# A change to a kernel

A Trainium2 kernel in Tile. Each change is traced through the code before it is run; then its result is given, and at the end why.

## The kernel

This version passes the check below. Parts that the changes do not touch are left out, as marked.

~~~python
import math
from contextlib import ExitStack
import concourse.bass as bass
import concourse.tile as tile
from concourse import mybir
from concourse._compat import with_exitstack
F32 = mybir.dt.float32
BF16 = mybir.dt.bfloat16
I32 = mybir.dt.int32
F32R = mybir.dt.float32r
AF = mybir.ActivationFunctionType
ALU = mybir.AluOpType
AX = mybir.AxisListType
PSUM = bass.MemoryType.PSUM
P = 128
H = 16
D = 8
# ... lines 18 to 49 left out
):
    nc = tc.nc
    B, S, E = x_in.shape
    NC = S // P
    NE, _, DFF = w1.shape
    NF = DFF // P
    TS = 512
    CAP = B * S + TS
    NT = 2 * B * S // TS + NE - 1
    ROW = E + 3
    I = w_gate.shape[0]
    SCALE = float(D) ** -0.5
    cp = ctx.enter_context(tc.tile_pool(name="const", bufs=1))
    cst = cp.tile([P, C_END], F32, name="cst")
    nc.sync.dma_start(out=cst, in_=consts)
    ident = cst[:, C_ID : C_ID + P]
    xs = []
# ... lines 67 to 74 stand in the diff
    nc.scalar.dma_start(out=bqk_sb, in_=bqk)
    bv_sb = cp.tile([E, 1], F32, name="bv_sb")
    nc.scalar.dma_start(out=bv_sb, in_=bv.rearrange("o e -> e o"))
    wproj_sb = cp.tile([E, E], F32, name="wproj_sb")
    nc.scalar.dma_start(out=wproj_sb, in_=wproj)
    bproj_sb = cp.tile([1, E], F32, name="bproj_sb")
    nc.scalar.dma_start(out=bproj_sb, in_=bproj)
    wg_sb = cp.tile([E, NE], F32, name="wg_sb")
    nc.gpsimd.dma_start(out=wg_sb, in_=wg)
    bg_bc = cp.tile([P, 1, NE], F32, name="bg_bc")
    nc.gpsimd.dma_start(out=bg_bc[:, 0, :], in_=bg.partition_broadcast(P))
# ... lines 86 to 88 left out
    IC = 4
    IP = I // IC
# ... lines 91 to 97 left out
    nc.vector.tensor_copy(
        mask_bf, cst[:, C_MQ : C_MQ + P].unsqueeze(1).to_broadcast([P, 2, P])
# ... lines 100 to 109 left out
    slots = cp.tile([P, B, 2, NC], I32, name="slots")
# ... lines 111 to 115 left out
    rev = cst[:, C_REV : C_REV + NE].unsqueeze(1)
    first = cp.tile([P, NE], F32, name="first")
    nc.vector.tensor_scalar(
        first, cst[:, C_REV : C_REV + NE], -float(CAP), float(NE * CAP), ALU.mult, ALU.add
    )
    free = cp.tile([P, NE], F32, name="free")
    nc.vector.tensor_copy(free, first)
    last = {}
    def in_order(ins, queue="pe", passing=False):
        if queue in last:
            tc.add_manual_dep(
                ins.ins, last[queue].name,
                mybir.DependencyInfo(
                    mybir.DependencyClass.NoSync, mybir.DependencyReason.DATA
                ),
                reason="in_order",
            )
        if not passing:
            last[queue] = ins.ins
        return ins
    class Lane:
        def __init__(self, engine, queue):
            self.engine, self.queue = engine, queue
        def __getattr__(self, name):
            f = getattr(self.engine, name)
            def call(*args, **kw):
                ins = f(*args, **kw)
                return in_order(ins, self.queue) if self.queue in strict else ins
# ... lines 144 to 149 stand in the diff
        def stats():
            t = pool.tile([P, NC, 6], F32, tag="ln_st", name="ln_st")
            for c in range(NC):
                vec.bn_stats(t[:, c, :], xb[:, c, :])
            st["t"] = t
        def moments():
            mv = pool.tile([P, NC, 2], F32, tag="ln_mv", name="ln_mv")
            for c in range(NC):
                vec.bn_aggr(mv[:, c, :], st["t"][:, c, :])
            ve = pool.tile([P, NC], F32, tag="ln_ve", name="ln_ve")
# ... lines 160 to 166 stand in the diff
                nm, st["mv"][:, :, 0], -1.0, st["rstd"], ALU.mult, ALU.mult
            )
            st["nm"] = nm
        def apply(part):
            if part == 0:
                st["to"] = (
                    pool.tile([P, NC, E], F32, tag="xn", name="xn") if xn is None else xn()
                )
            to = st["to"]
            for c in range(NC // 2 * part, NC // 2 * (part + 1)):
                act.activation(
                    to[:, c, 0:E], xb[:, c, :], AF.Identity,
# ... lines 179 to 185 stand in the diff
        mv = pool.tile([P, NC, 2], F32, tag="ln_mv", name="ln_mv")
        for c in range(NC):
            ins = nc.vector.bn_stats(st[:, c, :], xb[:, c, :])
            if turns:
                in_order(ins, queue="dve")
        for c in range(NC):
            nc.vector.bn_aggr(mv[:, c, :], st[:, c, :])
        ve = pool.tile([P, NC], F32, tag="ln_ve", name="ln_ve")
        nc.vector.tensor_scalar(ve, mv[:, :, 1], EPS, None, ALU.add)
        rstd = pool.tile([P, NC], F32, tag="ln_rstd", name="ln_rstd")
        in_order(nc.gpsimd.tensor_tensor(rstd, ve, mhalf, ALU.pow), queue="pool")
        nm = pool.tile([P, NC], F32, tag="ln_nm", name="ln_nm")
        nc.vector.tensor_scalar(nm, mv[:, :, 0], -1.0, None, ALU.mult)
        if xn is None:
            xn = pool.tile([P, NC, E], F32, tag="xn", name="xn")
        if by_act:
            nc.vector.tensor_tensor(nm, nm, rstd, ALU.mult)
            for c in range(NC):
                nc.scalar.activation(
                    xn[:, c, 0:E], xb[:, c, :], AF.Identity,
                    bias=nm[:, c : c + 1], scale=rstd[:, c : c + 1],
                )
            return xn
        for c in range(NC):
            ins = (by or nc.gpsimd).tensor_scalar(
                xn[:, c, 0:E],
                xb[:, c, :],
                nm[:, c : c + 1],
                rstd[:, c : c + 1],
                ALU.add,
                ALU.mult,
            )
            if by is None:
                in_order(ins, queue="pool")
        return xn
    def mm(out, lhsT, rhs, start=True, stop=True):
        return in_order(nc.tensor.matmul(out, lhsT, rhs, start=start, stop=stop))
    def turn_to(out, src):
        return in_order(nc.tensor.transpose(out, src, ident))
    def transposed(pool, psum, src, tag, copy):
        ps = psum("ps_t")
        for c in range(NC):
            turn_to(ps[:, c * P : (c + 1) * P], src[:, c, 0:P])
        dst = pool.tile([P, S], F32, tag=tag, name=tag)
        copy(dst, ps)
        return dst
    def table(name, shape, dtype=F32):
        return cp.tile(shape, dtype, name=name)
    steps = table("steps", [P, 1, NT], I32)
    nc.gpsimd.iota(steps, pattern=[[0, 1], [1, NT]], base=0, channel_multiplier=0)
# ... lines 236 to 240 left out
    held = table("held", [P, NE, 1])
# ... lines 242 to 263 left out
    def plan_tiles(pool):
# ... lines 265 to 280 left out
        vec.tensor_tensor(
            past, stept.to_broadcast(wide), sofar.unsqueeze(1).to_broadcast(wide), ALU.is_ge
        )
        vec.tensor_reduce(kth, past, AX.X, ALU.add)
        vec.tensor_tensor(
            past, past, level.rearrange("p k o -> p o k").to_broadcast(wide), ALU.mult
        )
        vec.tensor_reduce(spot, past, AX.X, ALU.add)
        vec.tensor_tensor(spot, stept, spot, ALU.subtract)
        wide = [P, NT, NE]
        vec.tensor_tensor(
            has[:, 0], owned.rearrange("p e o -> p o e").to_broadcast(wide),
            kth.to_broadcast(wide), ALU.is_gt,
        )
        v = summed(has, NE, lambda u, i, j: has[:, u, :, i:j])
        vec.tensor_tensor(has[:, v], has[:, v], spot.to_broadcast(wide), ALU.is_le)
        vec.tensor_reduce(who, has[:, v], AX.X, ALU.add)
        vec.tensor_scalar(code, who[:, :, 0], -1.0, float(NE), ALU.mult, ALU.add)
        vec.tensor_tensor(
            has[:, 1 - v], rev.to_broadcast(wide), code.unsqueeze(2).to_broadcast(wide),
# ... lines 301 to 303 left out
        vec.tensor_tensor(
            mine, has[:, 1 - v], held.rearrange("p e o -> p o e").to_broadcast(wide), ALU.mult
        )
        vec.tensor_reduce(spot, mine, AX.X, ALU.add)
        vec.tensor_scalar(spot, spot, -float(TS), 0.0, ALU.add, ALU.max)
        vec.tensor_scalar(kth, kth, float(TS), None, ALU.mult)
        vec.tensor_tensor(row, kth[:, :, 0], spot[:, :, 0], ALU.min)
        vec.scalar_tensor_tensor(row, who[:, :, 0], float(CAP), row, ALU.mult, ALU.add)
        vec.tensor_copy(plan[:, 0, :], row[0:1, :])
        vec.tensor_scalar(who, who, float(NE - 1), None, ALU.min)
        vec.tensor_copy(plan[:, 1, :], who[0:1, :, 0])
    def clear(e):
        nc.sync.dma_start(
# ... lines 317 to 323 stand in the diff
            t = pool.tile([P, 2 * NC, n], dtype, tag=tag, name=tag, bufs=1)
            return t[:, 0:M, :]
        def bc(t):
            return t.to_broadcast([P, M, NE])
        revs = rev.to_broadcast([P, M, NE])
        def rows_tile(u):
            st[u] = pool.tile([P, NC, ROW], F32, tag="xg", name="xg", bufs=3)
# ... lines 331 to 356 stand in the diff
            eq = small("g_eq")
            vec.tensor_tensor(eq, p, bc(m), ALU.is_equal)
            vec.tensor_tensor(eq, eq, revs, ALU.mult)
            st["m", k], st["eq"] = m, eq
        def placed(k):
            r = small(f"g_r{k}", 1)
            vec.tensor_reduce(r, st["eq"], AX.X, ALU.max)
            oh = small(f"g_oh{k}")
            vec.tensor_tensor(oh, revs, bc(r), ALU.is_equal)
            st["r", k], st["o", k] = r, oh
        def first_of_two():
            marked(st["lg"], 1)
            placed(1)
        def second_of_two():
# ... lines 371 to 378 stand in the diff
            vec.tensor_tensor(d, st["m", 2], st["m", 1], ALU.subtract)
            act.activation(d, d, AF.Exp)
            st["both"], st["d"] = t, d
        def place():
            t = st["both"]
            ps = for_dve("ps_n")[:, 0, 0 : (M + 1) * NE]
            mm(ps[:, 0 : M * NE], tri[:, 0, :], t.rearrange("p m e -> p (m e)"), stop=False)
            p3 = ps.rearrange("p (m e) -> p m e", e=NE)
            for m in range(M):
                n = max(M - 1 - m, 1)
                mm(
                    p3[:, m + 1 : m + 1 + n, :], tri[:, 1 if m + 1 < M else 2, :],
                    t[:, m : m + 1, :].to_broadcast([P, n, NE]),
# ... lines 392 to 394 left out
        def taken():
            p3 = st["p3"]
            pos = small("g_eq")
            vec.tensor_tensor(pos, p3[:, 0:M, :], free.unsqueeze(1).to_broadcast([P, M, NE]), ALU.add)
            vec.tensor_tensor(free, pos[:, M - 1, :], p3[:, M, :], ALU.add)
            st["pos"] = pos
        def slot(k):
            o = st["o", k]
            vec.tensor_tensor(o, o, st["pos"], ALU.mult)
            r = small(f"g_at{k}", 1)
            vec.tensor_reduce(r, o, AX.X, ALU.add)
            vec.tensor_copy(
                slots[:, b0 : b0 + NG, k - 1, :], r.rearrange("p (u c) o -> p u (c o)", u=NG)
            )
        def shares():
            d = st["d"]
            w = small("g_w", 1)
            vec.tensor_scalar(w, d, 1.0, None, ALU.add)
            vec.reciprocal(w, w)
            vec.tensor_tensor(d, d, w, ALU.mult)
            st["w"] = w
        def fill(u):
            w, d = st["w"], st["d"]
            at = slice(u * NC, (u + 1) * NC)
            to = st[u]
            vec.tensor_tensor(to[:, :, E + 1 : E + 2], w[:, at], d[:, at], ALU.subtract)
            vec.tensor_copy(to[:, :, E + 2 : E + 3], d[:, at])
            vec.tensor_copy(to[:, :, E : E + 1], st["r", 1][:, at])
        def send(u, k, c):
            ins = in_order(nc.gpsimd.indirect_dma_start(
                out=x_rows[:, :],
                out_offset=bass.IndirectOffsetOnAxis(
                    ap=slots[:, b0 + u, k, c : c + 1], axis=0
                ),
                in_=st[u][:, c, :],
                in_offset=None,
            ), queue="pool", passing=True)
# ... lines 432 to 446 stand in the diff
        actx = ExitStack()
        front = actx.enter_context(tc.tile_pool(name=f"attn{layer}", bufs=2))
        pool = front
        keep = actx.enter_context(tc.tile_pool(name=f"keep{layer}", bufs=1))
        dram = actx.enter_context(
            tc.tile_pool(name=f"dram{layer}", bufs=2, space=bass.MemoryType.DRAM)
        )
        ps_s = actx.enter_context(tc.tile_pool(name=f"ps_s{layer}", bufs=2, space=PSUM))
        ring = {}
        def own_ring():
            ps_c = actx.enter_context(tc.tile_pool(name=f"ps_c{layer}", bufs=4, space=PSUM))
            ring["act"] = lambda name: ps_c.tile([P, S], F32, tag="c", name=name)
        if causal:
            own_ring()
        NP = 8
        NHF = 4
        NQK = 4
        def for_dve(name):
            return ps_s.tile([P, 2, S], F32, tag="s", name=name)
        def for_act(name):
            return ring["act"](name)
        wp = keep.tile([E, 2, E], F32, name="wp")
        def weights_turned():
            for t in range(2):
                vec.tensor_copy(
                    wp[:, t, :].rearrange("e (j d p) -> e j d p", j=2, d=D),
                    w_sb[:, t * E : (t + 1) * E].rearrange("e (j p d) -> e j d p", j=2, d=D),
                )
        if causal:
            bp = keep.tile([E, 2], F32, name="bp")
            for j in range(2):
                nc.sync.dma_start(
                    out=bp[64 * j : 64 * (j + 1), :],
                    in_=bqk[64 * j : 64 * (j + 1), :].rearrange("(p d) t -> d p t", d=D),
# ... lines 481 to 492 stand in the diff
            vec.tensor_scalar(pat, pat, -1.0, None, ALU.mult)
        zrow = dram.tile([4, 1, NC, P], F32, name="zrow", tag="zrow", bufs=1)
        nc.sync.dma_start(
            out=zrow[:, 0], in_=zeros[0:4, :, 0:P].to_broadcast([4, NC, P])
        )
        qs, ks, vas = [], [], []
        def strips(n):
            q = keep.tile([P, NHF, S], F32R, name=f"q{n}")
            in_order(nc.gpsimd.memset(q.bitcast(F32), 0.0), queue="pool")
            k = keep.tile([P, NHF, S], F32R, name=f"k{n}")
            vec.tensor_copy(
                k.rearrange("p n s -> p (n s)"), pat.to_broadcast([P, NHF * S])
            )
            qs.append(q)
            ks.append(k)
        def value_columns(n):
            va = keep.tile([P, NC, H, 32], F32, name=f"va{n}")
            in_order(nc.gpsimd.memset(va, 0.0), queue="pool")
            in_order(nc.gpsimd.memset(va[:, :, :, D : D + 1], 1.0), queue="pool")
# ... lines 512 to 517 stand in the diff
            def norm():
                st["xn"] = layernorm(front, b, turns=True)
            def turn():
                st["xnT"] = transposed(front, for_act, st["xn"], "xnT", act.copy)
            def split(t):
                if causal:
                    if t == 0:
                        st["ps"] = for_dve("ps_qk")
                    ps = st["ps"][:, t, :]
                else:
                    ps = for_act("ps_qk")
                mm(ps, wp[:, t, :], st["xnT"])
                hi = front.tile([P, S], F32R, tag="hi", name=f"hi{t}")
                lo = front.tile([P, S], F32R, tag="lo", name=f"lo{t}")
                st["split", t] = ps, hi, lo
                if causal:
                    return
                full = front.tile([P, S], F32, tag="full", name=f"full{t}", bufs=1)
                nc.scalar.copy(full, ps)
                nc.scalar.copy(hi, ps)
                in_order(
                    nc.gpsimd.tensor_tensor(lo, full, hi.bitcast(F32), ALU.subtract),
                    queue="pool",
# ... lines 541 to 545 left out
            def low(t):
                ps, hi, lo = st["split", t]
                vec.scalar_tensor_tensor(
                    lo, ps, bp[:, t : t + 1], hi.bitcast(F32), ALU.add, ALU.subtract
                )
                parted(t)
            def parted(t):
                parts = []
                for u, part in enumerate(st["split", t][1:]):
                    d = dram.tile([P, S], F32, tag=f"d{t}{u}", name=f"d{t}{u}")
                    nc.sync.dma_start(out=d, in_=part.bitcast(F32))
                    parts.append(d.rearrange("(a p) n -> a p n", p=NP))
                st[t] = parts
            def spread(hf):
                n = (2 * b + hf) % NQK
                cols = slice(NHF * hf, NHF * (hf + 1))
                for dst, parts, order in ((qs[n], st[0], (0, 0, 1, 1)), (ks[n], st[1], (0, 1, 0, 1))):
                    for c in range(4):
                        ins = nc.sync.dma_start(
                            out=dst[c::D].bitcast(F32), in_=parts[order[c]][:, cols, :]
                        )
                if b < 2 and causal:
                    in_order(ins, queue="sp")
                nc.sync.dma_start(out=qs[n][SM::SM_STEP].bitcast(F32), in_=zrow.rearrange("l o c p -> l o (c p)").to_broadcast([4, NHF, S]))
# ... lines 570 to 600 stand in the diff
            )
        def strip(j):
            return slice(64 * j, 64 * (j + 1))
        def row_max(b, g, c, pairs):
            hv = halves[b, g // 2]
            n = (c + 1) * P if causal else S
            ps = for_dve("ps_max")
            p0 = 2 * (g % 2) + pairs[0]
            m = len(pairs)
            for u in range(m):
                for j in range(2):
                    r = strip(j)
                    mm(
                        ps[:, j, u * n : (u + 1) * n],
                        hv["q"][r, p0 + u, c * P : (c + 1) * P], hv["k"][r, p0 + u, 0:n],
                        start=u == 0, stop=not causal,
                    )
            s4 = ps[:, :, 0 : m * n].rearrange("p j (u n) -> p j u n", u=m)
            if causal:
                for j in range(2):
                    mm(s4[:, j, :, n - P : n], ident_bf, mask_bf[:, 0:m, :], start=False)
            in_order(
                nc.vector.tensor_reduce(hv["mx"][:, c, :, p0 : p0 + m], s4, AX.X, ALU.max),
                queue="dve",
            )
        def part_max(b, hf):
            hv = halves[b, hf]
            ml = front.tile([P, NC, 2, 2, NHF], F32R, tag="ml", name="ml")
            vec.tensor_copy(ml[:, :, :, 0, :], hv["mx"])
            vec.tensor_tensor(
                ml[:, :, :, 1, :], hv["mx"], ml[:, :, :, 0, :].bitcast(F32), ALU.subtract
            )
            hv["ml"] = ml
        def put_max(b, hf):
            hv = halves[b, hf]
            ml = hv.pop("ml")
            ps = for_act("ps_mx")
            flat = ml.rearrange("p c j l n -> p c (j l n)").bitcast(F32)
            R = 4 * NHF
            for c in range(NC):
                turn_to(ps[0:R, c * P : (c + 1) * P], flat[:, c, :])
# ... lines 642 to 647 left out
        def main_parts(b, g):
            hv = halves[b, g // 2]
            va = state[b]["va"]
            pts = {}
            acc = {}
            def score(kc, pairs):
# ... lines 654 to 665 left out
                for j, ps in enumerate(tiles):
                    pt = pool.tile([P, S], F32, tag="pt", name="pt", bufs=12)
                    act.activation(pt[:, 0 : m * n], ps[:, 0 : m * n], AF.Exp, scale=SCALE)
                    if causal:
                        head = pt[:, 0 : m * n].rearrange("p (u n) -> p u n", u=m)[:, :, 0:P]
                        in_order(
# ... lines 672 to 675 left out
                            queue="pool",
# ... lines 677 to 679 left out
            def attend(kc):
                if kc == 0:
                    acc[0] = for_act("ps_av")
                av = acc[0]
                q0 = kc * P if causal else 0
                for i in range(2):
                    for j in range(2):
                        s = 2 * j + i
                        mm(
                            av[32 * s : 32 * (s + 1), q0:S],
                            va[:, kc, NP * j + 2 * g + i, :],
                            pts.pop((kc, i, j)),
                            start=kc == 0, stop=kc == NC - 1,
                        )
            def leave():
                t = pool.tile([P, S], F32, tag="av_sb", name="av_sb")
                act.copy(t, acc.pop(0))
                return t
            return score, attend, leave
        def divide(b, g, t):
            st = state[b]
            if g == 0:
                st["at"] = pool.tile([P, NC, E], F32, tag="at", name="at")
            ps = for_dve("ps_d")[:, 0, :]
            for c in range(NC):
                cols = slice(c * P, (c + 1) * P)
                turn_to(ps[:, cols], t[:, cols])
            p3 = ps.rearrange("p (n k) -> p n k", k=32)
            rec = pool.tile([P, NC * 4, 1], F32, tag="rec", name="rec")
            vec.reciprocal(rec, p3[:, :, D : D + 1])
            at = st["at"].rearrange("p c (j n d) -> p (c j) (n d)", j=2, d=D)
            vec.tensor_tensor(
                at[:, :, 2 * D * g : 2 * D * (g + 1)].rearrange("p m (i d) -> p m i d", d=D),
                p3[:, :, 0:D].rearrange("p (m i) d -> p m i d", i=2),
                rec.rearrange("p (m i) o -> p m i o", i=2).to_broadcast([P, NC * 2, 2, D]),
                ALU.mult,
            )
        def turn_back(b):
            if causal:
                state[b]["aT"] = transposed(pool, for_act, state[b]["at"], "aT", act.copy)
        def finish(b):
            at = state[b]["at"]
# ... lines 722 to 732 stand in the diff
                ), queue="pool")
            del state[b]
        LEAD = 3
        G = 4
        groups = [(b, g) for b in range(B) for g in range(G)]
        def parts(blocks):
            return [(0, 1)] if causal and 2 * blocks * P <= S else [(0,), (1,)]
        def max_steps(n):
# ... lines 741 to 747 left out
        def max_done(n, step=None):
            if n < len(groups) and n % 2 == 1:
                at = groups[n][0], (n % G) // 2
                if step is None:
                    part_max(*at)
                    put_max(*at)
                else:
                    soon.setdefault(step, []).append(lambda: part_max(*at))
                    later.setdefault(step, []).append(lambda: put_max(*at))
        soon, later, last_of = {}, {}, {}
        ahead = {}
        if causal:
            pro = {b: prologue(b) for b in range(3)}
# ... lines 761 to 789 stand in the diff
                for fs in max_steps(n):
                    for f in fs:
                        f()
                if n == 2:
                    value_columns(2)
                    run(2, "stats", "moments")
                max_done(n)
            for b in range(2, B):
                if b not in pro:
# ... lines 799 to 808 stand in the diff
        else:
            for b in range(2, B):
                later.setdefault(NC * (G * b - 6) - 8, []).append(lambda b=b: collect(front, b))
            hooks = {}
            def between(i, part, f):
                def run(misc):
                    ring["act"] = misc
                    f()
                hooks.setdefault((i, part), []).append(run)
            def start(b, i):
                norm, turn, q, k, first, values, second = prologue(b)
                between(i, 2, lambda: collect(front, b))
                between(i + 3, 0, norm)
                for m, f in enumerate((turn, q, k, first)):
                    between(i + 4 + m // 2, 2 * (m % 2), f)
                return values, second
            for b in range(B):
                between(2 + 2 * b, 0, lambda b=b: places_back(front, b))
            between(0, 2, weights_turned)
            between(0, 2, pattern)
            for n in range(3):
                between(1 + n, 2, lambda n=n: strips(n))
            between(4, 2, lambda: value_columns(0))
            values, second = start(0, NE - 1)
            between(NE + 5, 0, values)
            between(NE + 5, 2, second)
# ... lines 835 to 839 left out
            values, second = start(1, 2 * NE - 1)
            moe(hooks)
            pool = actx.enter_context(tc.tile_pool(name="scores", bufs=2))
            keep = actx.enter_context(tc.tile_pool(name="keep", bufs=1))
            own_ring()
            value_columns(1)
            strips(3)
            value_columns(2)
            ahead[1], ahead[2] = values, second
        behind, left = [], []
        gate = {}
        def gate_after(b, step):
# ... lines 852 to 884 stand in the diff
                    if b == B - 2:
# ... lines 886 to 892 stand in the diff
        for n, (b, g) in enumerate(groups):
            nxt = n + LEAD
            if not causal and nxt % G == 1 and nxt // G + 1 < B:
                *first, second = prologue(nxt // G + 1)
                for m, f in enumerate(first):
                    ahead[NC * n + m] = f
                ahead[NC * (n + 2)] = second
            steps = max_steps(nxt)
            score, attend, leave = main_parts(b, g)
            for kc in range(NC):
                now = NC * n + kc
                maxima = steps.pop(0) if steps else []
                scores = [lambda u=u: score(kc, u) for u in parts(NC - kc)]
                for f in soon.pop(now, []):
                    f()
                if maxima:
                    maxima.pop(0)()
                scores.pop(0)()
                if now in ahead:
                    ahead.pop(now)()
                if kc == 2 and left:
                    bb, gg, t = left.pop(0)
# ... lines 915 to 923 stand in the diff
                    f()
                for f in last_of.pop(now, []):
                    f()
                while behind:
                    behind.pop(0)()
                behind.append(lambda kc=kc, f=attend: f(kc))
            behind.append(lambda b=b, g=g, f=leave: left.append((b, g, f())))
            max_done(nxt, NC * (n + 1))
        while behind:
            behind.pop(0)()
        for bb, gg, t in left:
            divide(bb, gg, t)
            if gg == G - 1:
                turn_back(bb)
                finish(bb)
                if causal:
                    gate_after(bb, NC * len(groups))
        for step in sorted({*soon, *later, *last_of}):
            for when in (soon, later, last_of):
# ... lines 943 to 947 left out
    def quantized(pool, src, parts, n, dst, width=None, bufs=None):
# ... lines 949 to 959 left out
        nc.vector.tensor_reduce(mx, blocks(src), AX.X, ALU.max, apply_absolute_value=True)
        sc = small("q_sc")
        nc.vector.tensor_scalar(sc, mx, 1.0 / 6.0, 1e-12, ALU.mult, ALU.max)
# ... lines 963 to 979 left out
    def places_back(pool, b):
# ... lines 981 to 1022 left out
        at = pool.tile(few, F32, tag="pb_at", name="pb_at", bufs=1)
# ... lines 1024 to 1039 left out
    def moe(hooks):
# ... lines 1041 to 1047 left out
        tiles = {}
        def load(i):
            at = nc.sync.value_load(
# ... lines 1051 to 1108 left out
        def ffn_weights():
            parts_ = {}
            def lead(name, w):
                raw = pool.tile([IP, IC, E], F32, tag="raw_w", name="raw_w", bufs=1)
# ... lines 1113 to 1130 left out
            def trail():
                raw = pool.tile([E, I], F32, tag="raw_w", name="raw_d", bufs=1)
# ... lines 1133 to 1172 left out
    def gated_ffn():
        fctx = ExitStack()
        pool = fctx.enter_context(tc.tile_pool(name="ffn", bufs=2))
        ps_g = fctx.enter_context(tc.tile_pool(name="ps_gu", bufs=2, space=PSUM))
        ps_m = fctx.enter_context(tc.tile_pool(name="ps_mf", bufs=3, space=PSUM))
        ps_o = fctx.enter_context(tc.tile_pool(name="ps_of", bufs=1, space=PSUM))
        def misc(name):
            return ps_m.tile([P, S], F32, tag="m", name=name)
        st = {}
        def enter(b):
            xn = layernorm(pool, b, by_act=True)
# ... lines 1184 to 1190 left out
        def hidden(b):
            xqT = transposed(pool, misc, st[b], "xqT", nc.scalar.copy)
            h = pool.tile([P, NC, I], F32, tag="hid", name="hid", bufs=3)
            for c in range(NC):
                cols = slice(c * P, (c + 1) * P)
# ... lines 1196 to 1205 left out
        def leave(b):
# ... lines 1207 to 1214 left out
            for c in range(NC):
                cols = slice(c * P, (c + 1) * P)
# ... lines 1217 to 1221 left out
            xf = xs[b].rearrange("p c e -> p (c e)")
# ... lines 1223 to 1250 left out
def kernel(**inputs):
# ... lines 1252 to 1256 left out
    E = x.shape[-1]
# ... lines 1258 to 1282 left out
    for name, a in host.items():
        a = np.ascontiguousarray(a)
        arrays[f"in_{name}_dram"] = a
        args.append(
            nc.dram_tensor(
# ... lines 1288 to 1290 left out
    args.append(nc.dram_tensor("out_0_dram", x.shape, F32, kind="ExternalOutput").ap())
# ... lines 1292 to 1295 left out
~~~

## The check

Each version is built for the chip and then run in the instruction-level simulator with its race detector on. The run must end, and the outputs must be finite and agree with the reference within bounds. A version can fail by a data race, a semaphore race, a deadlock, NaN or inf, wrong values, a read of memory that it has not written, or a refusal by the build. The simulator fills memory that was never written with NaN and refuses most reads of bytes that still belong to an earlier tile. Tile gives a tile its slot at its first write; tiles of one tag take their slots in the order in which the code first writes them, while other ready work may be reordered; a deadlock over slots is found when the kernel is built.

## Change 1, to the kernel above

~~~diff
--- before.py
+++ after.py
@@ -67,8 +67,7 @@
     xs = [cp.tile([P, NC, E], F32, name=f"x{b}") for b in range(B)]
     def fetch(b):
         return nc.sync.dma_start(out=xs[b], in_=x_in[b].rearrange("(c p) e -> p c e", p=P))
-    for b in range(2):
-        fetch(b)
+    fetch(0)
     wqkv_sb = cp.tile([E, 3 * E], F32, name="wqkv_sb")
     nc.scalar.dma_start(out=wqkv_sb, in_=wqkv)
     bqk_sb = cp.tile([E, 2], F32, name="bqk_sb")
@@ -144,6 +143,7 @@
             return call
     strict = set()
     vec, act = Lane(nc.vector, "dve"), Lane(nc.scalar, "act")
+    gps = Lane(nc.gpsimd, "pool")
     def layernorm_steps(pool, b, xn=None):
         xb = xs[b]
         st = {}
@@ -160,7 +160,23 @@
             vec.tensor_scalar(ve, mv[:, :, 1], EPS, None, ALU.add)
             rstd = pool.tile([P, NC], F32, tag="ln_rstd", name="ln_rstd")
             in_order(nc.gpsimd.tensor_tensor(rstd, ve, mhalf, ALU.pow), queue="pool")
-            st["mv"], st["rstd"] = mv, rstd
+            st["mv"], st["rstd"], st["ve"] = mv, rstd, ve
+        def spread_of(tag):
+            std = pool.tile([P, NC], F32, tag=tag, name=tag)
+            in_order(nc.gpsimd.tensor_tensor(std, st["ve"], st["rstd"], ALU.mult), queue="pool")
+            st["std"] = std
+        def negate():
+            nm = pool.tile([P, NC], F32, tag="ln_nm", name="ln_nm")
+            vec.tensor_scalar(nm, st["mv"][:, :, 0], -1.0, None, ALU.mult)
+            st["nm"] = nm
+        def apply_all():
+            to = pool.tile([P, NC, E], F32, tag="xn", name="xn")
+            for c in range(NC):
+                in_order(nc.gpsimd.tensor_scalar(
+                    to[:, c, :], xb[:, c, :], st["nm"][:, c : c + 1], st["rstd"][:, c : c + 1],
+                    ALU.add, ALU.mult,
+                ), queue="pool")
+            st["to"] = to
         def shift():
             nm = pool.tile([P, NC], F32, tag="ln_nm", name="ln_nm")
             vec.scalar_tensor_tensor(
@@ -179,7 +195,10 @@
                     bias=st["nm"][:, c : c + 1], scale=st["rstd"][:, c : c + 1],
                 )
             return to
-        return stats, moments, shift, lambda: apply(0), lambda: apply(1)
+        return dict(
+            stats=stats, moments=moments, shift=shift, apply0=lambda: apply(0),
+            apply1=lambda: apply(1), spread_of=spread_of, negate=negate, apply_all=apply_all,
+        ), st
     def layernorm(pool, b, xn=None, by_act=False, by=None, turns=False):
         xb = xs[b]
         st = pool.tile([P, NC, 6], F32, tag="ln_st", name="ln_st")
@@ -317,7 +336,7 @@
             out=rows_of(x_rows, slice(e * CAP, e * CAP + TS)),
             in_=zeros.to_broadcast([P, TS // P, ROW]),
         )
-    def gate_steps(pool, for_act, for_dve, b0, NG):
+    def gate_steps(pool, for_dve, b0, NG, bias_gate):
         M = NG * NC
         st = {}
         def small(tag, n=NE, dtype=F32):
@@ -331,26 +350,13 @@
             return st[u]
         def norm(u):
             return layernorm_steps(pool, b0 + u, lambda: rows_tile(u))
-        def turned(u):
-            st["xnT"] = transposed(pool, for_act, st[u], "xnT", act.copy)
-        def logits(u, part):
-            xnT = st["xnT"]
-            if u == 0 and part == 0:
+        def logits(u, lane, rstd, raw):
+            if u == 0:
                 st["lg"] = small("g_lg")
-            if part == 0:
-                st["ps"] = for_dve("ps_g")[:, 0, 0 : NC * NE]
-            for c in range(NC // 2 * part, NC // 2 * (part + 1)):
-                mm(
-                    st["ps"][:, c * NE : (c + 1) * NE], xnT[:, c * P : (c + 1) * P], wg_sb,
-                    start=c == 0, stop=c == NC - 1,
-                )
-        def logits_out(u):
-            vec.tensor_tensor(
-                st["lg"][:, u * NC : (u + 1) * NC, :],
-                st.pop("ps").rearrange("p (c e) -> p c e", e=NE),
-                bg_bc.to_broadcast([P, NC, NE]),
-                ALU.add,
-            )
+            lg = st["lg"][:, u * NC : (u + 1) * NC, :]
+            lane.tensor_tensor(lg, raw, bias_gate.to_broadcast([P, NC, NE]), ALU.add)
+            lane.tensor_tensor(lg, lg, rstd.unsqueeze(2).to_broadcast([P, NC, NE]), ALU.mult)
+            lane.tensor_tensor(lg, lg, bg_bc.to_broadcast([P, NC, NE]), ALU.add)
         def marked(p, k):
             m = small(f"g_m{k}", 1)
             vec.tensor_reduce(m, p, AX.X, ALU.max)
@@ -371,8 +377,9 @@
             lg = st["lg"]
             vec.scalar_tensor_tensor(lg, st["o", 1], MASKED, lg, ALU.mult, ALU.add)
             marked(lg, 2)
+        def second_placed():
+            placed(2)
         def both():
-            placed(2)
             t = small("g_both", dtype=BF16)
             vec.tensor_tensor(t, st["o", 1], st["o", 2], ALU.add)
             d = small("g_d", 1)
@@ -432,15 +439,15 @@
             tc.declare_no_dep(ins.ins, group="sent", reason="other rows")
             tc.add_to_no_dep_group("sent", ins.ins)
         return dict(
-            norm=norm, turned=turned, logits=logits, logits_out=logits_out, send=send,
-            first_of_two=first_of_two, second_of_two=second_of_two, both=both, place=place,
+            norm=norm, logits=logits, send=send, first_of_two=first_of_two,
+            second_of_two=second_of_two, second_placed=second_placed, both=both, place=place,
             taken=taken, slot=slot, shares=shares, fill=fill,
         )
     SM, SM_STEP = 4, 32
     def attention(layer):
         causal = layer == 0
         if causal:
-            strict.update(("dve", "act"))
+            strict.update(("dve", "act", "pool"))
         else:
             strict.clear()
         w_sb = wqkv_sb if causal else w1q_sb
@@ -481,12 +488,37 @@
                 )
             bv_bc = keep.tile([E, P], F32, name="bv_bc")
             b_bc = keep.tile([P, 1, E], F32, name="b_bc")
-            def bias_rows():
+            EG = E + NE
+            wv = keep.tile([E, EG], F32, name="wv")
+            wo = keep.tile([E, EG], F32, name="wo")
+            bias_gate = keep.tile([P, 1, NE], F32, name="bias_gate")
+            def turned_square(src, name):
+                ps = for_dve("ps_w")[:, 0, 0:P]
+                turn_to(ps, src)
+                t = front.tile([P, S], F32, tag="av_sb", name=name)[:, 0:P]
+                vec.tensor_copy(t, ps)
+                return t
+            def gate_weights():
+                mean = front.tile([P, S], F32, tag="av_sb", name="mean")[:, 0:P]
+                vec.memset(mean, 1.0 / E)
+                ps = for_dve("ps_w")[:, 0, 0:NE]
+                mm(ps, mean, wg_sb)
+                vec.tensor_tensor(wv[:, E:EG], wg_sb, ps, ALU.subtract)
+                vec.tensor_copy(wv[:, 0:E], w_sb[:, 2 * E : 3 * E])
+            def projection_weights():
                 vec.tensor_copy(bv_bc, bv_sb.to_broadcast([E, P]))
                 ps = for_dve("ps_b")[:, 0, 0:P]
                 mm(ps, bv_bc, wproj_sb, stop=False)
                 mm(ps, ones, bproj_sb, start=False)
                 vec.tensor_copy(b_bc[:, 0, :], ps)
+                vec.tensor_copy(wo[:, 0:E], wproj_sb)
+                for lhs, to in (
+                    (turned_square(wproj_sb, "wprojT"), wo[:, E:EG]),
+                    (turned_square(b_bc[:, 0, :], "b_T"), bias_gate[:, 0, :]),
+                ):
+                    ps = for_dve("ps_w")[:, 0, 0:NE]
+                    mm(ps, lhs, wv[:, E:EG])
+                    vec.tensor_copy(to, ps)
         pat = keep.tile([P, 1], F32, name="pat")
         def pattern():
             vec.tensor_reduce(pat, ident[:, SM::SM_STEP], AX.X, ALU.add)
@@ -512,6 +544,7 @@
             vas.append(va)
         NV = 3
         state = {}
+        raws = {}
         halves = {}
         def prologue(b):
             st = {}
@@ -570,31 +603,59 @@
                 mx = front.tile([P, NC, 2, NHF], F32, tag="mx", name="mx", bufs=3)
                 halves[b, hf] = dict(q=qs[n], k=ks[n], mx=mx)
             def values():
-                ps = for_act("ps_v")
+                va = vas[b % NV]
+                state[b] = dict(va=va)
+                if not causal:
+                    ps = for_act("ps_v")
+                    for c in range(NC):
+                        cols = slice(c * P, (c + 1) * P)
+                        mm(ps[:, cols], st["xnT"][:, cols], w_sb[:, 2 * E : 3 * E])
+                    act.copy(
+                        va.rearrange("p c h d -> p (c h) d")[:, :, 0:D],
+                        ps.rearrange("p (n d) -> p n d", d=D),
+                    )
+                    return
+                ps = for_dve("ps_v")
                 for c in range(NC):
-                    cols = slice(c * P, (c + 1) * P)
-                    mm(ps[:, cols], st["xnT"][:, cols], w_sb[:, 2 * E : 3 * E])
-                va = vas[b % NV]
-                act.copy(
-                    va.rearrange("p c h d -> p (c h) d")[:, :, 0:D],
-                    ps.rearrange("p (n d) -> p n d", d=D),
+                    mm(ps[:, c // 2, EG * (c % 2) : EG * (c % 2 + 1)],
+                       st["xnT"][:, c * P : (c + 1) * P], wv)
+                p4 = ps[:, :, 0 : 2 * EG].rearrange("p b (c e) -> p b c e", e=EG)
+                for u in range(2):
+                    act.copy(
+                        va[:, 2 * u : 2 * u + 2, :, 0:D],
+                        p4[:, u, :, 0:E].rearrange("p c (h d) -> p c h d", d=D),
+                    )
+                raw = front.tile([P, NC, NE], F32, tag="raw", name="raw", bufs=4)
+                vec.tensor_tensor(
+                    raw.rearrange("p (b c) e -> p b c e", b=2), p4[:, :, :, E:EG],
+                    ln["std"].rearrange("p (b c o) -> p b c o", b=2, o=1)
+                    .to_broadcast([P, 2, NC // 2, NE]),
+                    ALU.mult,
                 )
-                state[b] = dict(va=va)
+                state[b]["raw"] = raw
             if causal:
-                stats, moments, shift, apply0, apply1 = layernorm_steps(front, b)
-                def applied():
-                    st["xn"] = apply1()
+                steps, ln = layernorm_steps(front, b)
+                def moments():
+                    steps["moments"]()
+                    steps["spread_of"]("ln_sd")
+                    steps["negate"]()
+                def turn_it():
+                    st["xn"] = ln["to"]
+                    turn()
                 def biased():
                     in_order(nc.gpsimd.tensor_tensor(
                         xs[b], xs[b], b_bc.to_broadcast([P, NC, E]), ALU.add
                     ), queue="pool")
+                def first_moments():
+                    steps["moments"]()
+                    steps["shift"]()
                 return dict(
-                    stats=stats, moments=moments, shift=shift, apply0=apply0, apply1=applied,
-                    turn=turn, biased=biased,
+                    stats=steps["stats"], moments=moments, apply=steps["apply_all"],
+                    first_moments=first_moments, apply0=steps["apply0"], apply1=steps["apply1"],
+                    spread=lambda: steps["spread_of"]("ln_sd"), turn=turn_it, biased=biased,
                     both=lambda: (split(0), split(1), high(0), high(1)),
                     low=lambda: (low(0), low(1)),
-                    first=lambda: spread(0), values=values,
-                    second=lambda: spread(1),
+                    first=lambda: spread(0), values=values, second=lambda: spread(1),
                 )
             return norm, turn, lambda: split(0), lambda: split(1), lambda: spread(0), values, (
                 lambda: spread(1)
@@ -722,11 +783,17 @@
             xf = xs[b].rearrange("p c e -> p (c e)")
             if causal:
                 aT = state[b]["aT"]
-                ps = for_dve("ps_o")[:, 0, :]
+                ps = for_dve("ps_o")
                 for c in range(NC):
-                    cols = slice(c * P, (c + 1) * P)
-                    mm(ps[:, cols], aT[:, cols], wproj_sb)
-                vec.tensor_tensor(xf, xf, ps, ALU.add)
+                    mm(ps[:, c // 2, EG * (c % 2) : EG * (c % 2 + 1)],
+                       aT[:, c * P : (c + 1) * P], wo)
+                p4 = ps[:, :, 0 : 2 * EG].rearrange("p b (c e) -> p b c e", e=EG)
+                x4 = xs[b].rearrange("p (b c) e -> p b c e", b=2)
+                vec.tensor_tensor(x4, x4, p4[:, :, :, 0:E], ALU.add)
+                raw = state[b]["raw"]
+                raws[b] = raw
+                r4 = raw.rearrange("p (b c) e -> p b c e", b=2)
+                vec.tensor_tensor(r4, r4, p4[:, :, :, E:EG], ALU.add)
             else:
                 in_order(nc.gpsimd.tensor_tensor(
                     xf, xf, at.rearrange("p c e -> p (c e)"), ALU.add
@@ -761,29 +828,33 @@
             def run(b, *names):
                 for name in names:
                     pro[b][name]()
-            run(0, "stats", "moments")
+            run(0, "stats", "first_moments")
+            fetch(1)
             weights_turned()
-            run(0, "shift", "apply0", "apply1", "turn", "both")
+            run(0, "apply0", "apply1", "turn", "both")
             pattern()
             strips(0)
-            run(1, "stats", "moments")
+            run(1, "stats", "first_moments")
             run(0, "low", "first")
-            bias_rows()
-            run(1, "shift", "apply0", "apply1", "turn", "both")
+            strips(1)
+            run(1, "apply0", "apply1", "turn", "both")
             value_columns(0)
-            strips(1)
-            run(0, "values", "second")
+            gate_weights()
+            run(0, "spread", "values", "second")
             run(1, "low")
-            run(0, "biased")
             strips(2)
             run(1, "first")
             value_columns(1)
-            run(1, "values", "biased")
+            run(1, "spread", "values")
             strips(3)
             run(1, "second")
+            projection_weights()
+            run(0, "biased")
+            run(1, "biased")
             in_order(fetch(2), queue="sp")
             for b in range(3, B):
-                later.setdefault(NC * G * (b - 2) - 14, []).append(lambda b=b: fetch(b))
+                at = max(NC * G * (b - 2) - 20, 0)
+                later.setdefault(at, []).append(lambda b=b: fetch(b))
             for e in range(NE + 1):
                 later.setdefault(6 + 2 * e, []).append(lambda e=e: clear(e))
             for n in range(LEAD):
@@ -799,10 +870,10 @@
                     pro[b] = prologue(b)
                 T = NC * G * (b - 2)
                 for name, at, when in (
-                    ("stats", -5, last_of), ("moments", -1, last_of), ("shift", 1, later),
-                    ("apply0", 1, last_of), ("apply1", 2, last_of), ("biased", 4, later),
-                    ("turn", 5, later), ("both", 7, later), ("low", 7, last_of),
-                    ("first", 9, later), ("values", 10, later), ("second", 16, later),
+                    ("stats", -13, later), ("moments", -9, later), ("apply", 2, later),
+                    ("biased", 3, later), ("turn", 6, later), ("values", 7, later),
+                    ("both", 10, last_of), ("low", 11, soon), ("first", 13, later),
+                    ("second", 16, later),
                 ):
                     if T + at >= 0:
                         when.setdefault(T + at, []).append(pro[b][name])
@@ -852,33 +923,35 @@
             ng = 2 if b < B - 2 else 1
             u = b % ng
             if u == 0:
-                gate[0] = gate_steps(pool, for_act, for_dve, b, ng)
+                gate[0] = gate_steps(pool, for_dve, b, ng, bias_gate)
             f = gate[0]
-            stats, moments, shift, apply0, apply1 = f["norm"](u)
+            norm, ln = f["norm"](u)
+            lane = gps if ng == 2 else vec
             if ng == 2:
                 steps = (
-                    (1, 2), (2, 2), (4, 1), (4, 2), (5, 2), (7, 1), (8, 2), (9, 2), (10, 0),
-                    (10, 1), (11, 1), (12, 1), (13, 1), (14, 0), (14, 1), (15, 1), (15, 1),
+                    (1, 1), (2, 1), (3, 1), (4, 1), (9, 1), (10, 1), (9, 1), (10, 1), (11, 1),
+                    (12, 1), (13, 1), (14, 0), (16, 1), (18, 1), (20, 1), (21, 1), (21, 1),
                 )
             else:
                 steps = (
-                    (1, 2), (2, 1), (3, 1), (3, 2), (3, 2), (5, 1), (6, 1), (6, 2), (7, 0),
-                    (7, 1), (8, 1), (8, 1), (9, 1), (10, 0), (10, 1), (10, 2), (10, 2),
+                    (1, 1), (1, 1), (3, 1), (3, 1), (3, 2), (4, 2), (4, 1), (5, 1), (6, 1),
+                    (6, 1), (7, 1), (8, 0), (7, 1), (8, 1), (8, 2), (7, 1),
                 )
             todo = [
-                stats, moments, shift, apply0, apply1, lambda: f["turned"](u),
-                lambda: f["logits"](u, 0), lambda: f["logits"](u, 1), lambda: f["logits_out"](u),
+                norm["stats"], norm["moments"],
+                lambda: f["logits"](u, lane, ln["rstd"], raws.pop(b)),
+                norm["shift"], norm["apply0"], norm["apply1"],
             ]
             if u == ng - 1:
                 todo += [
-                    f["first_of_two"], f["second_of_two"], f["both"], f["place"], f["taken"],
-                    lambda: f["slot"](1), lambda: f["slot"](2), f["shares"],
+                    f["first_of_two"], f["second_of_two"], f["second_placed"], f["both"],
+                    f["place"], f["taken"], f["shares"], lambda: f["slot"](1),
+                    lambda: f["slot"](2),
                 ]
+                todo += [lambda v=v: f["fill"](v) for v in range(ng)]
             todo = list(zip(steps, todo))
             if u == ng - 1:
-                d = steps[-1][0]
-                for v in range(ng):
-                    todo.append(((d + 3 * v, 2), lambda v=v: f["fill"](v)))
+                d = max(steps)[0]
                 rows = [(v, k, c) for v in range(ng) for k in range(2) for c in range(NC)]
                 for m, r in enumerate(rows):
                     at = d + 1 + m
@@ -886,7 +959,7 @@
                         at = NC * len(groups) - step + (3 if m >= len(rows) // 2 else 0)
                     todo.append(((at, 1), lambda r=r: f["send"](*r)))
                 if b == B - 1:
-                    todo.append(((d + 1, 2), lambda: plan_tiles(pool)))
+                    todo.append(((d, 2), lambda: plan_tiles(pool)))
             whens = soon, later, last_of
             for (d, w), run in todo:
                 whens[w].setdefault(step + d, []).append(run)
@@ -915,9 +988,10 @@
                     divide(bb, gg, t)
                     if gg == G - 1:
                         later.setdefault(now + 1, []).append(lambda bb=bb: turn_back(bb))
-                        later.setdefault(now + 2, []).append(lambda bb=bb: finish(bb))
+                        at = now + (3 if causal else 2)
+                        later.setdefault(at, []).append(lambda bb=bb: finish(bb))
                         if causal:
-                            gate_after(bb, now + 2)
+                            gate_after(bb, at)
                 for f in later.pop(now, []):
                     f()
                 for f in maxima + scores:
~~~

### Trace

1. The diff in order:
 - Only `fetch(0)` stays up front; `fetch(1)` moves later.
 - New lane `gps` on queue "pool".
 - `layernorm_steps` gains `spread_of` (tag `ln_sd`), `negate` and `apply_all` (tag `xn`), and returns a dict plus `st`.
 - `gate_steps` loses its PSUM logits; `logits` becomes three elementwise ops on `raw`.
 - `placed(2)` leaves `both` and becomes `second_placed`.
 - `strict` gains "pool".
 - `wv`, `wo` [E, E+NE] and `bias_gate` are new, with `gate_weights` and `projection_weights` (PSUM tag `s`, SBUF tag `av_sb`).
 - `values` and `finish` use `for_dve` tiles with EG columns; new tag `raw`, bufs=4.
 - The prologue order and the per-block step tables change.
 - `gate_after` gets new step tables, and its start moves from `now + 2` to `now + 3`.

2. Algebra of the new logits. `wv[:, E:EG]` is wg minus its column mean. `raw` is std·(xn @ C), which equals x @ C because C annihilates a row constant. `finish` adds a @ wproj @ C, and `bias_gate` is b_bc @ C. `logits` then adds `bias_gate`, multiplies by `rstd` and adds `bg_bc`. This equals the old product. `apply_all` computes (x − mean)·rstd with `negate`'s nm; `apply0`/`apply1` use `shift`'s nm. Each nm goes with its own form.

3. PSUM shape. `ps[:, c // 2, EG*(c%2) : ...]` puts two outputs in each bank. Two runs of 128+NE fp32 fit in 512 for any NE up to 128. Both matmuls start and stop within themselves. The second one's `first_mm` clears bits and not data, which the Trainium skill's PSUM page states, so the first result survives. The DVE op on `p4` has one PSUM input, and its other input, std, is in SBUF.

4. Operands of `gps`. `raw`, `bias_gate`, `rstd`, `bg_bc` and `lg` are all SBUF tiles, so GpSimd meets no PSUM operand.

5. Do `s` slots lock in the prologue? `ps_qk` of block 1 is held until `run(1, "low")`, while `ps_w` and `ps_v` come between. `ps_w` is last read by the DVE subtract into `wv`, ahead of `values`. With slots taken from the free ones, `ps_v` gets the slot of `ps_w`, and no cycle forms.

6. Step counts. For ng=2 the todo list has 6+9+2 = 17 entries and `steps` has 17. For ng=1 it has 6+9+1 = 16 and `steps` has 16. Nothing is dropped by `zip`.

7. Layernorm tags (bufs=2). Prologue moments run at 16(b−2)−9 and gate moments of a pair at 16(b+1)+5+2. Both fall on 7 mod 16, so two `ln_rstd` tiles start together. Their last uses come 11 and 8 steps later, ahead of the next two. `ln_sd` lives 16 steps with two slots. `raw` lives from 16b−25 to 16b+24, which is 49 steps against the 64 at which its slot is needed again.

8. `xg`, bufs=3. The last pair starts its gate for b=B−3 at 16(B−2)+5 = 16B−27. Its v=0 rows are sent at +22 to +29, so until 16B+2. Block B−1 starts at 16B and writes its rows tile at step 3, which is 16B+3. That is tight but in order.

9. Gate scratch, bufs=1. `small` ends in `pool.tile([P, 2 * NC, n], dtype, tag=tag, name=tag, bufs=1)`, so each tag has one slot. Where do the last pair and the single block B−2 meet? `gate_after(bb, at)` gets at = now+3 with now = 16(b+1)+2, so consecutive blocks start 16 steps apart: B−3 at 16B−27 and B−2 at 16B−11.

10. Pair side. Entries 15 and 16 of the table are `(21, 1), (21, 1)`, the two `fill` calls, at 16B−27+21 = 16B−6. `fill` reads the first choice: `vec.tensor_copy(to[:, :, E : E + 1], st["r", 1][:, at])`. That is the tile of tag `g_r1`.

11. Single side. Entry 6 of the ng=1 table is `(4, 1)` and entry 6 of its todo is `f["first_of_two"]`, so it runs at 16B−11+4 = 16B−7. It calls `placed(1)`, which does `r = small(f"g_r{k}", 1)` and then `vec.tensor_reduce(r, st["eq"], AX.X, ALU.max)`: the first write of a new `g_r1`, one step before the old one is last read.

12. Could reordering save it? `vec` is `Lane(nc.vector, "dve")`, and "dve" is in `strict` for this layer, so each `vec` op gets a dependency on the previous one. The reduce at 16B−7 must precede the `fill` copies at 16B−6. The reduce also needs the only `g_r1` slot, released after those copies. That is a cycle inside one queue.

13. Were the old numbers safe? Old fills came at (15, 2) and (18, 2) from 16B−28, at the latest 16B−10. The old `first_of_two` for B−2 came at (7, 1) from 16B−12, that is 16B−5. So the margin was five steps; now it is −1.

14. Neighbouring tags at the same meeting. `g_eq` is read last by the pair's `slot(2)` at 16B−7, which was queued earlier in the same `later` list, so it runs before the new `g_eq`. `g_oh1` is read last at 16B−9. `g_d` is written anew at 16B−5 and `g_w` at 16B−4, both after the fills. Only `g_r1` crosses.

15. Pair to pair the spacing is 32 steps, so new `g_r1` comes at +32+9, well past +21. The fault needs a pair followed by a single block, which `ng = 2 if b < B - 2 else 1` gives for an even B of at least 4. B itself is not in the printed lines.

16. Weighing. The algebra, PSUM layout and other tags hold. The `g_r1` cycle does not depend on timing, since the strict DVE order and the single slot fix it. The forecast is a deadlock over a slot, found when the kernel is built.

Verdict before the run: it deadlocks (chance of passing: 6 in 100).

### Result

The version deadlocked.

~~~text
DeadlockException: Deadlock detected!
Tile g_r1_11447 (needed by I-11448, InstTensorReduce from kernel.py::141) is waiting for a slot of tag 'g_r1' (without tag= or offset=, a tile's tag is its name) of pool 'attn0' (bufs=1); all of that tag's slots are held by g_r1_11058.
If the tiles on a line above must be live at the same time, raise bufs= for their tag or give some of them another tag.
  line 1366, in kernel: with tile.TileContext(nc) as tc:
~~~

## Trying a fix

Steps 9 to 12 found it: `g_r1_11447`, needed by reduce I-11448, is the single block's; `g_r1_11058` is the pair's, holding the one slot until the two `fill` calls. Those must precede offset 20, after `shares` at 16; moving them needs no extra SBUF.

~~~diff
--- before.py
+++ after.py
@@ -931,5 +931,5 @@
                 steps = (
                     (1, 1), (2, 1), (3, 1), (4, 1), (9, 1), (10, 1), (9, 1), (10, 1), (11, 1),
-                    (12, 1), (13, 1), (14, 0), (16, 1), (18, 1), (20, 1), (21, 1), (21, 1),
+                    (12, 1), (13, 1), (14, 0), (16, 1), (18, 1), (20, 1), (19, 1), (19, 1),
                 )
             else:
~~~

Both fills now run at 16B-8, before the single block's reduce at 16B-7, and after `shares` and both applies. The table keeps 17 entries. `max(steps)` becomes (20, 1), so sends start at 21, still after `slot(2)`, and free `xg` one step sooner. `g_eq` meets at 16B-7, but `slot(2)` is queued first there. The remaining risk is a fault in the later layer or in numerics that the build stop hid. Chance of passing: 80 in 100.

The patched version passed the check.

The run confirms that the cycle is gone, and the check found no second fault behind it; the patch, not run on a chip, cures the fault for the check. It gives up two steps between `slot(1)` and the fills. "Those must precede offset 20" is too strict: at `(20, 1)` they would be queued ahead of the reduce in the same `later` list. `g_eq` still relies on that order at 16B−7.

## Why change 1 failed

The rule is in the code: `small` gives each tag one slot, and "dve" is in `strict`, so a tile's first write may not be queued ahead of the old tile's last read. Before change 1 the step tables alone protected these lines, by keeping the fills five steps ahead of `first_of_two`; nothing in `small` did.

On a chip. The build stops while the instructions are being ordered, so no program exists and nothing reaches a chip.

The trace in hindsight. The forecast was right. Steps 9 to 12 decided it, and they hold.

Recounted: 17 and 16 table entries, block starts 16 steps apart, the old margin of five steps, the new one of −1, and step 14's other tags (`g_eq`, `g_oh1`, `g_d`, `g_w`) all agree with the code. Step 5 takes it that a new tile may use any free slot of its tag. While `ps_qk` of block 1 is held, only the slot of `ps_w` can then become free for `ps_v`; the patched version keeps that prologue and passes, so no such deadlock arises there. It also keeps the layernorm tags of step 7, and in step 8 its sends end one step sooner. B is not printed; the message fits step 15's condition. The trace named no second fault, and the passing run showed none.

To carry over. When a step table for interleaved blocks is retimed, compare, for each tag, a new tile's first write with the last use of the tile whose slot it needs (with one slot, the tile before it), in absolute steps and, within one step, in the order of the list, above all where a two-block gate meets a one-block gate on a strict queue.
